# A change to a kernel

A Trainium2 kernel in raw Bass. Each change is traced through the code before it is run; then its result is given, and at the end why.

## The kernel

This version passes the check below. Parts that the changes do not touch are left out, as marked.

~~~python
from contextlib import ExitStack
import concourse.bass as bass
from concourse import mybir
F32 = mybir.dt.float32
I32 = mybir.dt.int32
ALU = mybir.AluOpType
ACT = mybir.ActivationFunctionType
X_AXIS = mybir.AxisListType.X
P = 128
LN_EPS = 1e-5
L2_EPS = 1e-12
QK_SCALE = 10.0
MASKED = -1.0e30
RSQRT_MAGIC = float(0x5F3759DF)
NORM_LINKS = 14
def ds(start, size):
    return bass.ds(start, size)
class Link:
    def __init__(self, engine, sem, base):
        self.engine, self.sem, self.base, self.n = engine, sem, base, 0
    def __call__(self, instruction):
        self.n += 1
        instruction.then_inc(self.sem, 1)
        self.engine.wait_ge(self.sem, self.base + self.n)
def sandwich_kernel(nc, x, w_qkv, w_out, ln_g, ln_b, Wq, Wk, Wv, q_scale, k_scale, Wo, gate_w, gate_b,
                    w1, b1, w2, b2, out):
    NB, S, E = x.shape
    ST = S // P
    NT = NB * ST
    H1 = 16
    D1 = E // H1
    H2, _, D2 = q_scale.shape
    NP = H2 * D2 // P
    NE, _, FF = w1.shape
    FC = FF // P
    assert E == P and ST == 2 and D2 * 2 == P and H2 == 2 * NP
# ... lines 37 to 40 left out
    with ctx:
        def sb(name, shape, dt=F32):
            return ctx.enter_context(nc.sbuf_tensor(name, shape, dt))
        def sem(name):
            return ctx.enter_context(nc.semaphore(name))
        bank = [ctx.enter_context(nc.psum_tensor(f"bank{i}", [P, 512], F32)) for i in range(8)]
        xres = sb("xres", [P, NT * P])
        hTres = sb("hTres", [P, NT * P])
        moe0 = sb("moe0", [P, NT * P])
        gates = sb("gates", [P, NT * NE])
        wqkv_sb = sb("wqkv_sb", [P, 3 * E])
        wout_sb = sb("wout_sb", [P, E])
        wq_sb = sb("wq_sb", [P, H2 * D2])
        wk_sb = sb("wk_sb", [P, H2 * D2])
        wv_sb = sb("wv_sb", [P, H2 * D2])
        wo_sb = sb("wo_sb", [P, NP, E])
        gw_sb = sb("gw_sb", [P, NE])
        w1_sb = sb("w1_sb", [P, NE, FF])
        w2_sb = sb("w2_sb", [P, NE * FC, E])
        b2_sb = sb("b2_sb", [NE, E])
        R_B1, R_QS, R_KS, R_G, R_B, R_GB = 0, NE * FC, NE * FC + NP, NE * FC + 2 * NP, NE * FC + 2 * NP + 1, NE * FC + 2 * NP + 2
        vrows = sb("vrows", [P, P])
        vcols = sb("vcols", [P, P])
        qks = sb("qks", [P, NP])
        gspread = sb("gspread", [P, 3, P])
        gnat = sb("gnat", [P, 2, P])
        gbnat = sb("gbnat", [P, NE])
        ident = sb("ident", [P, P])
        headmask = sb("headmask", [P, H1])
        causal = sb("causal", [P, 2, P])
        blockones = sb("blockones", [P, P])
        eps12 = sb("eps12", [P, 1])
# ... lines 73 to 80 left out
        xh = sb("xh", [P, ST, P])
        xT = sb("xT", [P, S])
        qT = sb("qT", [P, S])
        kT = sb("kT", [P, S])
        kz = sb("kz", [P, H1, S])
        vaug = sb("vaug", [P, ST, H1, D1 + 1])
        nmax = sb("nmax", [P, 4, ST])
        prob = sb("prob", [P, 3, ST, S])
        probT = sb("probT", [P, 2, ST, S])
        rsum = sb("rsum", [P, ST, H1])
        onat = sb("onat", [P, ST, P])
        oT = sb("oT", [P, S])
        tmp = sb("tmp", [P, CT, P])
# ... lines 94 to 111 stand in the diff
        glog = sb("glog", [P, ST, NE])
        gmx = sb("gmx", [P, ST])
        gsm = sb("gsm", [P, ST])
        gnorm = sb("gnorm", [P, ST, NE])
        gT = sb("gT", [NE, S])
        hid = sb("hid", [P, 2, FC, CW])
        acc = sb("acc", [P, CT, P])
        gch = sb("gch", [P, CT, NE])
        fin = sb("fin", [P, 2, CT, P])
        s_x, s_wa, s_wb, s_wc, s_vec, s_out = (sem(n) for n in ("s_x", "s_wa", "s_wb", "s_wc", "s_vec", "s_out"))
        s_vz, s_const, s_zero, s_vcol_ps, s_vcols, s_spread, s_nat_ps, s_nat = (
            sem(n) for n in ("s_vz", "s_const", "s_zero", "s_vcol_ps", "s_vcols", "s_spread", "s_nat_ps", "s_nat"))
        s_cst1 = sem("s_cst1")
        s_link = sem("s_link")
        a_xh, a_xT_ps, a_xT, a_qk_ps, a_v_ps, a_qT, a_kT, a_kz, a_v = (
# ... lines 127 to 136 stand in the diff
        block = ctx.enter_context(nc.Block())
        XQ = 4
        x_rows = x.rearrange("b (i p) e -> p (b i) e", p=P)
        out_rows = out.rearrange("b (i p) e -> p (b i) e", p=P)
        xres_t = xres[:, :].rearrange("p (t e) -> p t e", e=P)
        @block.sync
        def _(sp):
            sp.wait_ge(s_vz, 1)
            n = NT // XQ
            sp.dma_start(xres_t[:, 0:n, :], x_rows[:, 0:n, :]).then_inc(s_x, 16)
            sp.dma_start(wqkv_sb[:, :], w_qkv).then_inc(s_wa, 16)
# ... lines 148 to 150 left out
            sp.dma_start(vrows[R_B1:R_B1 + NE * FC, :], b1.rearrange("e (c f) -> (e c) f", f=P)).then_inc(s_vec, 16)
# ... lines 152 to 154 left out
            sp.dma_start(vrows[R_B:R_B + 1, :], ln_b.rearrange("(a d) -> a d", a=1)).then_inc(s_vec, 16)
            sp.dma_start(vrows[R_GB:R_GB + 1, 0:NE], gate_b.rearrange("(a d) -> a d", a=1)).then_inc(s_vec, 16)
            for w_sb, w in ((wq_sb, Wq), (wk_sb, Wk), (wv_sb, Wv), (gw_sb, gate_w), (b2_sb, b2)):
# ... lines 158 to 162 left out
            with sp.Fori(0, NCH // 2) as ii:
                for j in range(2):
                    sp.wait_ge(c_fin, ii * 2 + (j + 2))
                    sp.dma_start(out_rows[:, ds(ii * (2 * CT) + j * CT, CT), :], fin[:, j, :, :]).then_inc(s_out, 16)
            sp.wait_ge(s_out, 16 * (NCH + 1))
        @block.gpsimd
        def _(pool):
            pool.sem_inc(b_res, 1)
            nc.gpsimd.memset(vrows[:, :], 0.0).then_inc(s_vz, 1)
            nc.gpsimd.memset(ident[:, :], 0.0).then_inc(s_cst1, 1)
            nc.gpsimd.memset(headmask[:, :], 1.0).then_inc(s_cst1, 1)
            nc.gpsimd.memset(causal[:, :, :], 0.0).then_inc(s_cst1, 1)
            nc.gpsimd.memset(eps12[:, :], L2_EPS).then_inc(s_const, 1)
            pool.wait_ge(s_cst1, 3)
            nc.gpsimd.affine_select(out=ident[:, :], in_=ident[:, :], compare_op=ALU.not_equal, fill=1.0,
# ... lines 178 to 183 left out
            nc.gpsimd.affine_select(out=causal[:, 1, :], in_=causal[:, 1, :], compare_op=ALU.is_ge, fill=MASKED,
                                    base=0, pattern=[[-1, P]], channel_multiplier=1).then_inc(s_const, 1)
            pool.wait_ge(s_const, 6)
            HG = 4
            def mask_keys(b):
                pool.wait_ge(a_kT, b + 1)
                for j in range(H1 // HG):
                    nc.gpsimd.tensor_tensor(
                        kz[:, HG * j:HG * (j + 1), :],
                        kT[:, :].unsqueeze(1).broadcast_to([P, HG, S]),
                        headmask[:, HG * j:HG * (j + 1)].unsqueeze(2).broadcast_to([P, HG, S]),
# ... lines 195 to 203 stand in the diff
            nc.vector.memset(pad[:, carried[0] % 64:carried[0] % 64 + 1], 0.0)
        def rsqrt_steps(link, n, var, eps):
            v, t, i, a, y = (q[:, 0:n] for q in (rs_v, rs_t, rs_i, rs_a, rs_y))
            link(nc.vector.tensor_scalar_add(v, var, eps))
            link(nc.vector.tensor_single_scalar(t, v.bitcast(I32), 1, ALU.arith_shift_right))
            link(nc.vector.tensor_scalar(i, t, -1.0, RSQRT_MAGIC, ALU.mult, ALU.add))
            guess = i.bitcast(F32)
            for step in range(3):
                yy = guess if step == 0 else y
                link(nc.vector.tensor_tensor(a, yy, yy, ALU.mult))
                link(nc.vector.scalar_tensor_tensor(a, a, -0.5, v, ALU.mult, ALU.mult))
                link(nc.vector.scalar_tensor_tensor(y, a, 1.5, yy, ALU.add, ALU.mult))
        def norm_stats(link, tiles):
            n = len(tiles)
            for i, tile in enumerate(tiles):
                last = nc.vector.bn_stats(bst[:, i, :], tile)
            link(last)
            carry_wait()
            for i in range(n):
                last = nc.vector.bn_aggr(mv[:, i, :], bst[:, i, :])
            link(last)
            rsqrt_steps(link, n, mv[:, 0:n, 1], LN_EPS)
        def normalize(dst, src, i):
            return nc.vector.tensor_scalar(dst, src, mv[:, i, 0:1], rs_y[:, i:i + 1], ALU.subtract, ALU.mult)
        SB, TB = bank[0:3], bank[3:5]
# ... lines 229 to 237 stand in the diff
        def _(pe):
            pe.sem_inc(c_e, 1)
            pe.wait_ge(s_const, 6)
            pe.wait_ge(s_vec, 16 * 6)
            nc.tensor.transpose(bank[0][:, 0:P], vrows[:, :], ident[:, :]).then_inc(s_vcol_ps, 1)
            pe.wait_ge(s_spread, 1)
            for i in range(3):
                last = nc.tensor.transpose(bank[1][:, i * P:(i + 1) * P], gspread[:, i, :], ident[:, :])
            last.then_inc(s_nat_ps, 1)
            pe.wait_ge(s_nat, 1)
            pe.wait_ge(s_wa, 32)
            def a_turn_x(b):
                pe.wait_ge(a_xh, b + 1)
                for i in range(ST):
                    last = nc.tensor.transpose(VX[:, (ST + i) * P:(ST + i + 1) * P], xh[:, i, :], ident[:, :])
# ... lines 253 to 261 left out
            def a_batch(b, last_batch):
                pe.wait_ge(a_qT, b + 1)
                for k in range(H1 + 3):
# ... lines 265 to 274 left out
                    if 0 <= h < H1:
# ... lines 276 to 278 left out
                        for j in range(ST):
                            for i in range(ST):
                                last = nc.tensor.transpose(TB[h % 2][:, j * S + i * P:j * S + (i + 1) * P],
                                                           prob[:, h % 3, i, j * P:(j + 1) * P], ident[:, :])
# ... lines 283 to 293 left out
                if not last_batch:
                    a_turn_x(b + 1)
                pe.wait_ge(a_onat, b + 1)
                for i in range(ST):
                    last = nc.tensor.transpose(TB[0][:, i * P:(i + 1) * P], onat[:, i, :], ident[:, :])
                last.then_inc(a_oT_ps, 1)
                if not last_batch:
                    a_project(b + 1)
                pe.wait_ge(a_oT, b + 1)
                for i in range(ST):
                    last = nc.tensor.matmul(TB[1][:, i * P:(i + 1) * P], oT[:, i * P:(i + 1) * P], wout_sb[:, :],
                                            start=True, stop=True)
                last.then_inc(a_y, 1)
            a_turn_x(0)
            a_project(0)
            with pe.Fori(0, NB - 1) as b:
                a_batch(b, False)
            a_batch(NB - 1, True)
            pe.wait_ge(s_wb, 16 * 6)
# ... lines 313 to 380 stand in the diff
                        for p in range(NP):
# ... lines 382 to 449 stand in the diff
            pe.wait_ge(b_gbs, NB + 1)
            pe.wait_ge(b_exp, NB * H2)
            def c_up(ch, e):
                for c in range(FC):
                    if e >= 1:
                        pe.wait_ge(c_hid, ch * (NE * FC) + ((e - 1) * FC + c + 1))
                    nc.tensor.matmul(HB[c][:, :], w1_sb[:, e, c * P:(c + 1) * P], hTres[:, ds(ch * CW, CW)],
                                     start=True, stop=True).then_inc(c_h, 1)
            def c_down(ch, e):
                pe.wait_ge(c_hid, ch * (NE * FC) + (e + 1) * FC)
                if e >= 2:
                    pe.wait_ge(c_acc, ch * NE + e)
                else:
                    pe.wait_ge(c_acc, ch * NE + 1)
# ... lines 464 to 468 left out
            with pe.Fori(0, NCH) as ch:
                for e in range(NE + 1):
                    if e < NE:
# ... lines 472 to 475 left out
        def _(act):
            act.sem_inc(b_gbs, 1)
            nc.scalar.preload_act_table_set("natural_log_exp_and_others")
            def a_load_batch(b):
                act.wait_ge(a_xT_ps, b + 1)
                nc.scalar.copy(xT[:, :], VX[:, S:2 * S]).then_inc(a_xT, 1)
            def a_load_qk(b):
                act.wait_ge(a_qk_ps, b + 1)
                nc.scalar.copy(kT[:, :], QK[:, S:2 * S]).then_inc(a_kT, 1)
                nc.scalar.mul(qT[:, :], QK[:, 0:S], float(D1) ** -0.5).then_inc(a_qT, 1)
            def a_batch(b, last_batch):
                for k in range(H1):
# ... lines 488 to 490 left out
                    for i in range(ST):
                        last = nc.scalar.activation(prob[:, k % 3, i, :], SB[k % 3][:, i * S:(i + 1) * S], ACT.Exp,
                                                    bias=nmax[:, k % 4, i:i + 1], scale=1.0)
                    last.then_inc(a_exp, 1)
                if not last_batch:
                    a_load_batch(b + 1)
                act.wait_ge(a_oT_ps, b + 1)
                nc.scalar.copy(oT[:, :], TB[0][:, 0:S]).then_inc(a_oT, 1)
                if not last_batch:
                    a_load_qk(b + 1)
            a_load_batch(0)
            a_load_qk(0)
            with act.Fori(0, NB - 1) as b:
                a_batch(b, False)
# ... lines 505 to 577 stand in the diff
                for e in range(NE):
                    for c in range(FC):
                        act.wait_ge(c_h, ch * (NE * FC) + (e * FC + c + 1))
                        if c == 0:
                            act.wait_ge(c_e, ch * NE + max(e, 1))
                        nc.scalar.activation(hid[:, e % 2, c, :], HB[c][:, :], ACT.Gelu_apprx_tanh,
                                             bias=vcols[:, R_B1 + e * FC + c:R_B1 + e * FC + c + 1],
                                             scale=1.0).then_inc(c_hid, 1)
        @block.vector
        def _(dve):
            link0 = Link(dve, s_link, 0)
# ... lines 589 to 595 stand in the diff
            nc.vector.memset(blockones[D2:P, D2:P], 1.0).then_inc(s_const, 1)
            dve.wait_ge(s_vcol_ps, 1)
            link0(nc.vector.tensor_copy(vcols[:, :], bank[0][:, 0:P]))
            nc.vector.scalar_tensor_tensor(qks[:, :], vcols[:, R_QS:R_QS + NP], QK_SCALE, vcols[:, R_KS:R_KS + NP],
                                           ALU.mult, ALU.mult)
            for i, r in enumerate((R_G, R_B, R_GB)):
                last = nc.vector.tensor_copy(gspread[:, i, :], vcols[:, r:r + 1].broadcast_to([P, P]))
            last.then_inc(s_spread, 1)
            dve.wait_ge(s_nat_ps, 1)
            nc.vector.tensor_copy(gnat[:, :, :], bank[1][:, 0:2 * P].rearrange("p (a d) -> p a d", a=2))
            link0(nc.vector.tensor_copy(gbnat[:, :], bank[1][:, 2 * P:2 * P + NE]))
            nc.vector.tensor_copy(gbnat[:, 0:1], gbnat[:, 0:1]).then_inc(s_nat, 1)
            def x_tile(b, i):
                return xres[:, ds((b * ST + i) * P, P)]
            def a_norm_x(b, link):
                norm_stats(link, [x_tile(b, i) for i in range(ST)])
                for i in range(ST):
                    last = normalize(xh[:, i, :], x_tile(b, i), i)
# ... lines 614 to 624 left out
            def a_batch(b, link, last_batch):
                for k in range(H1 + 2):
# ... lines 627 to 634 left out
                    if k == 8 and not last_batch:
                        a_norm_x(b + 1, link)
                dve.wait_ge(a_pv, b * H1 + H1)
                link(nc.vector.reciprocal(rsum[:, :, :], O1[:, :, :, D1]))
                nc.vector.tensor_tensor(onat[:, :, :].rearrange("p i (h d) -> p i h d", h=H1), O1[:, :, :, 0:D1],
                                        rsum[:, :, :].unsqueeze(3).broadcast_to([P, ST, H1, D1]), ALU.mult
                                        ).then_inc(a_onat, 1)
                dve.wait_ge(a_y, b + 1)
                norm_stats(link, [TB[1][:, i * P:(i + 1) * P] for i in range(ST)])
                for i in range(ST):
                    last = normalize(tmp[:, i, :], TB[1][:, i * P:(i + 1) * P], i)
                link(last)
                for i in range(ST):
                    last = nc.vector.tensor_tensor(x_tile(b, i), x_tile(b, i), tmp[:, i, :], ALU.add)
# ... lines 649 to 652 left out
            A_LINKS = 2 * NORM_LINKS + 2
            with dve.Fori(0, NB - 1) as b:
                link = Link(dve, a_link, b * A_LINKS)
                a_batch(b, link, False)
                assert link.n == A_LINKS, link.n
            link = Link(dve, a_link, (NB - 1) * A_LINKS)
            a_batch(NB - 1, link, True)
            dve.wait_ge(a_ydone, NB + 1)
            def b_norm_x(b, link):
                norm_stats(link, [x_tile(b, i) for i in range(ST)])
                for i in range(ST):
                    last = normalize(tmp[:, i, :], x_tile(b, i), i)
                link(last)
                norm_stats(link, [tmp[:, i, :] for i in range(ST)])
# ... lines 667 to 720 stand in the diff
                                            gmx[:, :].unsqueeze(2).broadcast_to([P, ST, NE]), ALU.subtract).then_inc(b_glog, 1)
                    dve.wait_ge(b_gexp, b + 1)
                    link(nc.vector.tensor_reduce(gsm[:, :], gnorm[:, :, :], X_AXIS, ALU.add))
                    link(nc.vector.reciprocal(gmx[:, :], gsm[:, :]))
                    link(nc.vector.tensor_tensor(gnorm[:, :, :], gnorm[:, :, :],
                                                 gmx[:, :].unsqueeze(2).broadcast_to([P, ST, NE]), ALU.mult))
                    nc.vector.tensor_copy(gates[:, ds(b * (ST * NE), ST * NE)],
                                          gnorm[:, :, :].rearrange("p i e -> p (i e)")).then_inc(b_gate, 1)
            def b_batch(b, link, first, last_batch):
# ... lines 730 to 754 stand in the diff
            with dve.Fori(1, NB - 1) as b:
                link = Link(dve, b_link, (b - 1) * B_LINKS + n_first)
                b_batch(b, link, False, False)
# ... lines 758 to 766 stand in the diff
            def c_chunk(ch, half, link):
                dve.wait_ge(c_fin, ch + 1)
                nc.vector.tensor_copy(gch[:, :, :], gates[:, ds(ch * (CT * NE), CT * NE)].rearrange("p (i e) -> p i e", i=CT))
                link(nc.vector.tensor_copy(acc[:, :, :], moe0[:, ds(ch * CW, CW)].rearrange("p (i d) -> p i d", i=CT)))
                for e in range(NE):
                    dve.wait_ge(c_e, ch * NE + (e + 2))
                    for i in range(CT):
                        last = nc.vector.scalar_tensor_tensor(acc[:, i, :], EB[e % 2][:, i * P:(i + 1) * P],
                                                              gch[:, i, e:e + 1], acc[:, i, :], ALU.mult, ALU.add)
                    last.then_inc(c_acc, 1)
                    dve.wait_ge(c_acc, ch * NE + (e + 2))
                norm_stats(link, [acc[:, i, :] for i in range(CT)])
                for i in range(CT):
                    last = normalize(tmp[:, i, :], acc[:, i, :], i)
                link(last)
                link(nc.vector.tensor_tensor(acc[:, :, :], tmp[:, :, :],
                                             gnat[:, 0:1, :].broadcast_to([P, CT, P]), ALU.mult))
                link(nc.vector.tensor_tensor(tmp[:, :, :], acc[:, :, :],
                                             gnat[:, 1:2, :].broadcast_to([P, CT, P]), ALU.add))
                norm_stats(link, [tmp[:, i, :] for i in range(CT)])
                for i in range(CT):
                    last = normalize(acc[:, i, :], tmp[:, i, :], i)
                link(last)
                return nc.vector.tensor_tensor(fin[:, half, :, :], acc[:, :, :],
                                               xres[:, ds(ch * CW, CW)].rearrange("p (i d) -> p i d", i=CT), ALU.add)
            C_LINKS = 2 * NORM_LINKS + 5
            with dve.Fori(0, NCH // 2) as ii:
# ... lines 794 to 818 left out
~~~

## The check

Each version is built for the chip and then run in the instruction-level simulator with its race detector on. The run must end, and the outputs must be finite and agree with the reference within bounds. A version can fail by a data race, a semaphore race, a deadlock, NaN or inf, wrong values, a read of memory that it has not written, or a refusal by the build. The simulator fills memory that was never written with NaN and refuses most reads of bytes that still belong to an earlier tile.

## Change 1, to the kernel above

~~~diff
--- before.py
+++ after.py
@@ -94,18 +94,15 @@
         hT = sb("hT", [P, S])
         qTs = sb("qTs", [P, 2, S])
         sq = sb("sq", [P, 2, S])
-        rk = sb("rk", [P, S])
-        lq = sb("lq", [P, 4])
-        rq = sb("rq", [P, 4])
-        nrq = sb("nrq", [P, 2, ST, 2])
+        rr = sb("rr", [P, 2, S])
         kpair = sb("kpair", [P, 2, 2, S])
-        vpair = sb("vpair", [P, 4, ST, 2, D2 + 1])
+        vpair = sb("vpair", [P, 4, ST, P])
         smask = sb("smask", [P, 4, 3 * P])
         nmax2 = sb("nmax2", [P, 4, ST])
         prob2 = sb("prob2", [P, 4, 3 * P])
-        prob2T = sb("prob2T", [P, 2, 3 * P])
-        rsum2 = sb("rsum2", [P, ST, 2])
-        onat2 = sb("onat2", [P, ST, P])
+        prob2T = sb("prob2T", [P, 2, 2, 3 * P])
+        sums = sb("sums", [P, 2, 2, ST])
+        rblk = sb("rblk", [P, 2, 2, 3])
         oT2 = sb("oT2", [P, NP, S])
         h2n = sb("h2n", [P, ST, P])
         h2T = sb("h2T", [P, S])
@@ -127,10 +124,10 @@
             sem("a_" + n) for n in ("xh", "xT_ps", "xT", "qk_ps", "v_ps", "qT", "kT", "kz", "v"))
         a_s, a_nmax, a_exp, a_t, a_pT, a_pv, a_onat, a_oT_ps, a_oT, a_y, a_ydone, a_link = (
             sem("a_" + n) for n in ("s", "nmax", "exp", "t", "pT", "pv", "onat", "oT_ps", "oT", "y", "ydone", "link"))
-        b_xh, b_hT_ps, b_hT, b_qk_ps, b_sq, b_q, b_kn_ps, b_rk, b_lq, b_rq, b_nrq, b_k, b_v_ps, b_v = (
-            sem("b_" + n) for n in ("xh", "hT_ps", "hT", "qk_ps", "sq", "q", "kn_ps", "rk", "lq", "rq", "nrq", "k", "v_ps", "v"))
-        b_s, b_m, b_exp, b_t, b_pT, b_pv, b_onat, b_oT_ps, b_oT, b_y, b_link, b_l1 = (
-            sem("b_" + n) for n in ("s", "m", "exp", "t", "pT", "pv", "onat", "oT_ps", "oT", "y", "link", "l1"))
+        b_xh, b_hT_ps, b_hT, b_qk_ps, b_sq, b_n_ps, b_ln, b_rr, b_k, b_v_ps, b_v = (
+            sem("b_" + n) for n in ("xh", "hT_ps", "hT", "qk_ps", "sq", "n_ps", "ln", "rr", "k", "v_ps", "v"))
+        b_s, b_m, b_exp, b_rec, b_pn, b_t, b_pT, b_pv, b_oT, b_y, b_link, b_l1 = (
+            sem("b_" + n) for n in ("s", "m", "exp", "rec", "pn", "t", "pT", "pv", "oT", "y", "link", "l1"))
         b_h2n, b_h2T_ps, b_h2T, b_gl, b_glog, b_gexp, b_gate, b_gT_ps, b_gT, b_gb, b_gbs, b_res = (
             sem("b_" + n) for n in ("h2n", "h2T_ps", "h2T", "gl", "glog", "gexp", "gate", "gT_ps", "gT", "gb", "gbs", "res"))
         c_h, c_hid, c_e, c_acc, c_link, c_fin = (sem("c_" + n) for n in ("h", "hid", "e", "acc", "link", "fin"))
@@ -195,9 +192,23 @@
                         ALU.mult).then_inc(a_kz, 1)
             with pool.Fori(0, NB) as b:
                 mask_keys(b)
-            with pool.Fori(0, NB) as b:
+            def b_normalize(b, p):
+                pool.wait_ge(b_rec, b * NP + (p + 1))
+                for t in range(2):
+                    pr = prob2[:, (2 * p + t) % 4, :].rearrange("q (n s) -> q n s", n=3)
+                    nc.gpsimd.tensor_tensor(pr, pr, rblk[:, p % 2, t, :].unsqueeze(2).broadcast_to([P, 3, P]),
+                                            ALU.mult).then_inc(b_pn, 1)
+            def b_keep_input(b):
                 pool.wait_ge(b_h2T, b + 1)
                 nc.gpsimd.tensor_copy(hTres[:, ds(b * S, S)], h2T[:, :]).then_inc(b_res, 1)
+            for p in range(NP):
+                b_normalize(0, p)
+            with pool.Fori(1, NB) as b:
+                for p in range(NP):
+                    b_normalize(b, p)
+                    if p == 3:
+                        b_keep_input(b - 1)
+            b_keep_input(NB - 1)
         carried = [0]
         def carry_wait():
             carried[0] += 1
@@ -229,9 +240,7 @@
         QK, VX, OB = bank[5], bank[6], bank[7]
         O1 = OB[:, 0:ST * H1 * (D1 + 1)].rearrange("p (i h d) -> p i h d", i=ST, h=H1)
         S2, T2 = bank[0:2], bank[3:5]
-        QK2, VN2, OB2, Y2 = bank[5], bank[6], bank[7], bank[2]
-        O2 = OB2[:, 0:ST * 2 * (D2 + 1)].rearrange("p (i h d) -> p i h d", i=ST, h=2)
-        QN2 = T2[0][:, 3 * P:3 * P + 4]
+        QK2, N2, OV2, Y2 = bank[5], bank[6], bank[7], bank[2]
         HB, EB = bank[0:4], bank[4:6]
         BLOCKS = ((0, 0), (1, 0), (1, 1))
         @block.tensor
@@ -313,68 +322,57 @@
             def b_turn_x(b, first):
                 pe.wait_ge(b_xh, b + 1)
                 if not first:
-                    pe.wait_ge(b_gbs, b)
-                for i in range(ST):
-                    last = nc.tensor.transpose(Y2[:, (ST + i) * P:(ST + i + 1) * P], xh[:, i, :], ident[:, :])
+                    pe.wait_ge(b_gT, b - 1)
+                for i in range(ST):
+                    last = nc.tensor.transpose(Y2[:, i * P:(i + 1) * P], xh[:, i, :], ident[:, :])
                 last.then_inc(b_hT_ps, 1)
             def b_project_qk(b, p):
                 if p == 0:
                     pe.wait_ge(b_hT, b + 1)
-                pe.wait_ge(b_q, b * NP + p)
                 pe.wait_ge(b_k, b * NP + p)
                 w = slice(p * P, (p + 1) * P)
                 nc.tensor.matmul(QK2[:, 0:S], wq_sb[:, w], hT[:, :], start=True, stop=True)
                 nc.tensor.matmul(QK2[:, S:2 * S], wk_sb[:, w], hT[:, :], start=True, stop=True).then_inc(b_qk_ps, 1)
-            def b_project_v(b, p):
-                for i in range(ST):
-                    last = nc.tensor.matmul(VN2[:, i * P:(i + 1) * P], hT[:, i * P:(i + 1) * P],
+            def b_project_v(b, p, early):
+                if not early:
+                    pe.wait_ge(b_oT, b * NP + (p - 3))
+                for i in range(ST):
+                    last = nc.tensor.matmul(OV2[:, S + i * P:S + (i + 1) * P], hT[:, i * P:(i + 1) * P],
                                             wv_sb[:, p * P:(p + 1) * P], start=True, stop=True)
                 last.then_inc(b_v_ps, 1)
             def b_norms(b, p):
                 pe.wait_ge(b_sq, b * NP + (p + 1))
-                for i in range(ST):
-                    nc.tensor.matmul(QN2[:, 2 * i:2 * i + 2], sq[:, 0, i * P:(i + 1) * P], blockones[:, 0:P:D2],
-                                     start=True, stop=True)
-                nc.tensor.matmul(VN2[:, S:2 * S], blockones[:, :], sq[:, 1, :], start=True, stop=True).then_inc(b_kn_ps, 1)
-            def b_scores(b, p, first):
-                pe.wait_ge(b_q, b * NP + (p + 1))
-                pe.wait_ge(b_k, b * NP + (p + 1))
+                nc.tensor.matmul(N2[:, :], blockones[:, :], sq[:, :, :].rearrange("p a s -> p (a s)"),
+                                 start=True, stop=True).then_inc(b_n_ps, 1)
+            def b_scores(b, p, t, first):
+                h = 2 * p + t
+                if h >= 2 or not first:
+                    pe.wait_ge(b_m, b * H2 + (h - 1))
+                nc.tensor.matmul(S2[t][:, 0:P], qTs[:, p % 2, 0:P], kpair[:, p % 2, t, 0:P], start=True, stop=True)
+                nc.tensor.matmul(S2[t][:, P:3 * P], qTs[:, p % 2, P:2 * P], kpair[:, p % 2, t, :],
+                                 start=True, stop=True).then_inc(b_s, 1)
+            def b_turn_probs(b, p, first):
                 for t in range(2):
                     h = 2 * p + t
-                    if h >= 2 or not first:
-                        pe.wait_ge(b_m, b * H2 + (h - 1))
-                    nc.tensor.matmul(S2[t][:, 0:P], qTs[:, p % 2, 0:P], kpair[:, p % 2, t, 0:P], start=True, stop=True)
-                    nc.tensor.matmul(S2[t][:, P:3 * P], qTs[:, p % 2, P:2 * P], kpair[:, p % 2, t, :],
-                                     start=True, stop=True).then_inc(b_s, 1)
-            def b_turn_probs(b, p, more):
-                if more:
-                    pe.wait_ge(b_lq, b * (2 * NP) + 2 * (p + 2))
-                for t in range(2):
-                    h = 2 * p + t
-                    pe.wait_ge(b_exp, b * H2 + (h + 1))
+                    pe.wait_ge(b_pn, b * H2 + (h + 1))
+                    if t == 0 and not first:
+                        pe.wait_ge(b_pT, b * H2 + h)
                     for n in range(3):
                         last = nc.tensor.transpose(T2[t][:, n * P:(n + 1) * P], prob2[:, h % 4, n * P:(n + 1) * P],
                                                    ident[:, :])
                     last.then_inc(b_t, 1)
-            def b_values(b, p):
-                pe.wait_ge(b_v, b * NP + (p + 1))
-                for t in range(2):
-                    h = 2 * p + t
-                    pe.wait_ge(b_pT, b * H2 + (h + 1))
-                    if t == 0:
-                        pe.wait_ge(b_oT, b * NP + p)
-                    for n, (i, j) in enumerate(BLOCKS):
-                        last = nc.tensor.matmul(O2[:, i, t, :], prob2T[:, t, n * P:(n + 1) * P], vpair[:, p % 4, j, t, :],
-                                                start=(j == 0), stop=(j == i))
+            def b_values(b, p, first):
+                if not first:
+                    pe.wait_ge(b_oT, b * NP + p)
+                pe.wait_ge(b_pT, b * H2 + 2 * (p + 1))
+                for j in range(ST):
+                    for t in range(2):
+                        last = nc.tensor.matmul(OV2[t * D2:(t + 1) * D2, j * P:S], vpair[:, p % 4, j, t * D2:(t + 1) * D2],
+                                                prob2T[:, p % 2, t, 2 * j * P:(2 + j) * P], start=(j == 0), stop=(j == 1))
                 last.then_inc(b_pv, 1)
-            def b_turn_out(b, p):
-                pe.wait_ge(b_onat, b * NP + (p + 1))
-                for i in range(ST):
-                    last = nc.tensor.transpose(OB2[:, i * P:(i + 1) * P], onat2[:, i, :], ident[:, :])
-                last.then_inc(b_oT_ps, 1)
-            YN = Y2[:, 2 * P:4 * P]
+            YN = Y2[:, 0:S]
             def b_epilogue(b, step):
-                if step == 0:
+                if step == 2:
                     pe.wait_ge(b_oT, b * NP + NP)
                     pe.wait_ge(b_gbs, b + 1)
                     for i in range(ST):
@@ -382,68 +380,68 @@
                             last = nc.tensor.matmul(YN[:, i * P:(i + 1) * P], oT2[:, p, i * P:(i + 1) * P], wo_sb[:, p, :],
                                                     start=(p == 0), stop=(p == NP - 1))
                     last.then_inc(b_y, 1)
-                if step == 1:
+                if step == 3:
                     pe.wait_ge(b_h2n, b + 1)
                     for i in range(ST):
                         last = nc.tensor.transpose(YN[:, i * P:(i + 1) * P], h2n[:, i, :], ident[:, :])
                     last.then_inc(b_h2T_ps, 1)
-                if step == 2:
+                if step == 4:
                     pe.wait_ge(b_h2T, b + 1)
                     for i in range(ST):
                         last = nc.tensor.matmul(YN[:, i * NE:(i + 1) * NE], h2T[:, i * P:(i + 1) * P], gw_sb[:, :],
                                                 start=True, stop=True)
                     last.then_inc(b_gl, 1)
-                if step == 3:
+                if step == 5:
                     pe.wait_ge(b_gate, b + 1)
                     for i in range(ST):
                         last = nc.tensor.transpose(YN[0:NE, i * P:(i + 1) * P], gnorm[:, i, :], ident[:, :])
                     last.then_inc(b_gT_ps, 1)
-                if step == 4:
+                if step == 7:
                     pe.wait_ge(b_gT, b + 1)
                     for i in range(ST):
                         last = nc.tensor.matmul(YN[:, i * P:(i + 1) * P], gT[:, i * P:(i + 1) * P], b2_sb[:, :],
                                                 start=True, stop=True)
                     last.then_inc(b_gb, 1)
+            def back(b, p, n):
+                return (b, p - n) if p >= n else (b - 1, p - n + NP)
             def b_batch(b, first, last_batch):
                 for p in range(NP):
                     more = p < NP - 1 or not last_batch
                     nb, np_ = (b, p + 1) if p < NP - 1 else (b + 1, 0)
                     if more:
                         b_project_qk(nb, np_)
-                    b_scores(b, p, first)
-                    before = p >= 1 or not first
-                    pb, pp = (b, p - 1) if p >= 1 else (b - 1, NP - 1)
-                    if before:
-                        b_turn_probs(pb, pp, True)
-                    if p >= 2:
-                        b_turn_out(b, p - 2)
-                    elif not first:
-                        b_turn_out(b - 1, NP - 2 + p)
+                    else:
+                        pe.wait_ge(b_k, b * NP + (p + 1))
+                    b_scores(b, p, 0, first)
                     if more:
-                        b_project_v(nb, np_)
-                    if before:
-                        pe.wait_ge(b_pT, pb * H2 + 2 * (pp + 1))
-                    if more:
+                        b_project_v(nb, np_, first and p < 3)
                         b_norms(nb, np_)
-                    if before:
-                        b_values(pb, pp)
-                    if not first and 1 <= p <= 5:
-                        b_epilogue(b - 1, p - 1)
+                    b_scores(b, p, 1, first)
+                    if not first or p >= 1:
+                        b_turn_probs(*back(b, p, 1), first and p == 1)
+                    if not first or p >= 2:
+                        if more:
+                            pe.wait_ge(b_v, nb * NP + (np_ + 1))
+                        b_values(*back(b, p, 2), first and p == 2)
+                    if not first:
+                        b_epilogue(b - 1, p)
                     if p == NP - 2 and not last_batch:
                         b_turn_x(b + 1, first)
             b_turn_x(0, True)
-            b_project_qk(0, 0)
-            b_project_v(0, 0)
+            b_project_qk0 = slice(0, P)
+            pe.wait_ge(b_hT, 1)
+            nc.tensor.matmul(QK2[:, 0:S], wq_sb[:, b_project_qk0], hT[:, :], start=True, stop=True)
+            nc.tensor.matmul(QK2[:, S:2 * S], wk_sb[:, b_project_qk0], hT[:, :], start=True, stop=True).then_inc(b_qk_ps, 1)
+            b_project_v(0, 0, True)
             b_norms(0, 0)
             b_batch(0, True, False)
             with pe.Fori(1, NB - 1) as b:
                 b_batch(b, False, False)
             b_batch(NB - 1, False, True)
             b_turn_probs(NB - 1, NP - 1, False)
-            b_turn_out(NB - 1, NP - 2)
-            b_values(NB - 1, NP - 1)
-            b_turn_out(NB - 1, NP - 1)
-            for step in range(5):
+            b_values(NB - 1, NP - 2, False)
+            b_values(NB - 1, NP - 1, False)
+            for step in range(NP):
                 b_epilogue(NB - 1, step)
             pe.wait_ge(s_wc, 32)
             pe.wait_ge(b_res, NB + 1)
@@ -505,73 +503,73 @@
             a_batch(NB - 1, True)
             def b_turned_x(b):
                 act.wait_ge(b_hT_ps, b + 1)
-                nc.scalar.activation(hT[:, :], Y2[:, S:2 * S], ACT.Identity, bias=vcols[:, R_B:R_B + 1],
+                nc.scalar.activation(hT[:, :], Y2[:, 0:S], ACT.Identity, bias=vcols[:, R_B:R_B + 1],
                                      scale=vcols[:, R_G:R_G + 1]).then_inc(b_hT, 1)
-            def b_qk(b, p):
+            def b_out(b, p, first):
+                if p == 0 and not first:
+                    act.wait_ge(b_y, b)
+                act.wait_ge(b_pv, b * NP + (p + 1))
+                nc.scalar.copy(oT2[:, p, :], OV2[:, 0:S]).then_inc(b_oT, 1)
+            def b_squares(b, p):
                 act.wait_ge(b_qk_ps, b * NP + (p + 1))
                 nc.scalar.activation(sq[:, :, :], QK2[:, :].rearrange("p (a s) -> p a s", a=2), ACT.Square).then_inc(b_sq, 1)
-                nc.scalar.activation(qTs[:, p % 2, :], QK2[:, 0:S], ACT.Copy, scale=qks[:, p:p + 1]).then_inc(b_q, 1)
             def b_norms(b, p):
-                act.wait_ge(b_kn_ps, b * NP + (p + 1))
-                nc.scalar.activation(rk[:, :], VN2[:, S:2 * S], ACT.Ln, bias=eps12[:, :], scale=1.0).then_inc(b_lq, 1)
-                nc.scalar.activation(lq[:, :], QN2, ACT.Ln, bias=eps12[:, :], scale=1.0).then_inc(b_lq, 1)
-                act.wait_ge(b_lq, b * (2 * NP) + 2 * (p + 1))
-                nc.scalar.activation(rk[:, :], rk[:, :], ACT.Exp, scale=-0.5).then_inc(b_rk, 1)
-                nc.scalar.activation(rq[:, :], lq[:, :], ACT.Exp, scale=-0.5).then_inc(b_rq, 1)
+                act.wait_ge(b_v_ps, b * NP + (p + 1))
+                nc.scalar.copy(vpair[:, p % 4, :, :], OV2[:, S:2 * S].rearrange("p (j d) -> p j d", j=ST)).then_inc(b_v, 1)
+                act.wait_ge(b_n_ps, b * NP + (p + 1))
+                norm = rr[:, :, :].rearrange("p a s -> p (a s)")
+                nc.scalar.activation(norm, N2[:, :], ACT.Ln, bias=eps12[:, :], scale=1.0).then_inc(b_ln, 1)
+                act.wait_ge(b_ln, b * NP + (p + 1))
+                nc.scalar.activation(norm, norm, ACT.Exp, scale=-0.5).then_inc(b_rr, 1)
             def b_exp_pair(b, p):
                 for t in range(2):
                     h = 2 * p + t
                     act.wait_ge(b_m, b * H2 + (h + 1))
                     nc.scalar.activation(prob2[:, h % 4, 0:P], smask[:, h % 4, 0:P], ACT.Exp,
-                                         bias=nmax2[:, h % 4, 0:1], scale=-1.0)
+                                         bias=nmax2[:, h % 4, 0:1], scale=-1.0, accum_out=sums[:, p % 2, t, 0:1])
                     nc.scalar.activation(prob2[:, h % 4, P:3 * P], smask[:, h % 4, P:3 * P], ACT.Exp,
-                                         bias=nmax2[:, h % 4, 1:2], scale=-1.0).then_inc(b_exp, 1)
-            def b_out(b, p):
-                act.wait_ge(b_oT_ps, b * NP + (p + 1))
-                nc.scalar.copy(oT2[:, p, :], OB2[:, 0:S]).then_inc(b_oT, 1)
+                                         bias=nmax2[:, h % 4, 1:2], scale=-1.0, accum_out=sums[:, p % 2, t, 1:2]
+                                         ).then_inc(b_exp, 1)
             def b_epilogue(b, step):
-                if step == 1:
+                if step == 3:
                     act.wait_ge(b_h2T_ps, b + 1)
                     act.wait_ge(b_res, b + 1)
-                    nc.scalar.activation(h2T[:, :], Y2[:, S:2 * S], ACT.Identity, bias=vcols[:, R_B:R_B + 1],
+                    nc.scalar.activation(h2T[:, :], Y2[:, 0:S], ACT.Identity, bias=vcols[:, R_B:R_B + 1],
                                          scale=vcols[:, R_G:R_G + 1]).then_inc(b_h2T, 1)
-                if step == 2:
+                if step == 4:
                     act.wait_ge(b_glog, b + 1)
                     nc.scalar.activation(gnorm[:, :, :], glog[:, :, :], ACT.Exp).then_inc(b_gexp, 1)
-                if step == 3:
+                if step == 5:
                     act.wait_ge(b_gT_ps, b + 1)
-                    nc.scalar.copy(gT[:, :], Y2[0:NE, S:2 * S]).then_inc(b_gT, 1)
-                if step == 4:
+                    nc.scalar.copy(gT[:, :], Y2[0:NE, 0:S]).then_inc(b_gT, 1)
+                if step == 7:
                     act.wait_ge(b_gb, b + 1)
-                    nc.scalar.copy(moe0[:, ds(b * S, S)], Y2[:, S:2 * S]).then_inc(b_gbs, 1)
+                    nc.scalar.copy(moe0[:, ds(b * S, S)], Y2[:, 0:S]).then_inc(b_gbs, 1)
             def b_batch(b, first, last_batch):
                 for p in range(NP):
                     more = p < NP - 1 or not last_batch
                     nb, np_ = (b, p + 1) if p < NP - 1 else (b + 1, 0)
+                    if not first or p >= 3:
+                        b_out(*((b, p - 3) if p >= 3 else (b - 1, p - 3 + NP)), first)
                     if more:
-                        b_qk(nb, np_)
-                    if p >= 2:
-                        b_out(b, p - 2)
-                    elif not first:
-                        b_out(b - 1, NP - 2 + p)
+                        b_squares(nb, np_)
+                        b_norms(nb, np_)
                     b_exp_pair(b, p)
-                    if more:
-                        b_norms(nb, np_)
-                    if not first and 1 <= p <= 5:
-                        b_epilogue(b - 1, p - 1)
+                    if not first:
+                        b_epilogue(b - 1, p)
                     if p == NP - 2 and not last_batch:
                         b_turned_x(b + 1)
             act.wait_ge(s_nat, 1)
             b_turned_x(0)
-            b_qk(0, 0)
+            b_squares(0, 0)
             b_norms(0, 0)
             b_batch(0, True, False)
             with act.Fori(1, NB - 1) as b:
                 b_batch(b, False, False)
             b_batch(NB - 1, False, True)
-            b_out(NB - 1, NP - 2)
-            b_out(NB - 1, NP - 1)
-            for step in range(5):
+            for p in range(NP - 3, NP):
+                b_out(NB - 1, p, False)
+            for step in range(NP):
                 b_epilogue(NB - 1, step)
             nc.scalar.preload_act_table_set("gelu_apprx_tanh_and_others")
             with act.Fori(0, NCH) as ch:
@@ -589,7 +587,6 @@
             for credit in (a_ydone, c_acc, c_fin):
                 dve.sem_inc(credit, 1)
             nc.vector.memset(vaug[:, :, :, D1:D1 + 1], 1.0)
-            nc.vector.memset(vpair[:, :, :, :, D2:D2 + 1], 1.0)
             nc.vector.memset(blockones[:, :], 0.0)
             link0(nc.vector.memset(kpair[:, :, :, :], 0.0))
             nc.vector.memset(blockones[0:D2, 0:D2], 1.0).then_inc(s_const, 1)
@@ -667,54 +664,41 @@
                 for i in range(ST):
                     last = normalize(xh[:, i, :], tmp[:, i, :], i)
                 last.then_inc(b_xh, 1)
-            def b_keys(b, p):
-                dve.wait_ge(b_lq, b * (2 * NP) + 2 * (p + 1))
-                nc.vector.tensor_copy(vpair[:, p % 4, :, :, 0:D2],
-                                      VN2[:, 0:S].rearrange("p (i h d) -> p i h d", i=ST, h=2)).then_inc(b_v, 1)
-                dve.wait_ge(b_rk, b * NP + (p + 1))
-                dve.wait_ge(b_rq, b * NP + (p + 1))
-                nc.vector.tensor_scalar_mul(nrq[:, p % 2, :, :], rq[:, :].rearrange("p (i t) -> p i t", i=ST), -1.0
-                                            ).then_inc(b_nrq, 1)
+            def b_normalize_qk(b, p):
+                dve.wait_ge(b_rr, b * NP + (p + 1))
+                nc.vector.scalar_tensor_tensor(qTs[:, p % 2, :], QK2[:, 0:S], qks[:, p:p + 1], rr[:, 0, :], ALU.mult, ALU.mult)
                 for t in range(2):
                     r = slice(t * D2, (t + 1) * D2)
-                    last = nc.vector.tensor_tensor(kpair[r, p % 2, t, :], QK2[r, S:2 * S], rk[r, :], ALU.mult)
+                    last = nc.vector.tensor_tensor(kpair[r, p % 2, t, :], QK2[r, S:2 * S], rr[r, 1, :], ALU.mult)
                 last.then_inc(b_k, 1)
-            def b_maxes(b, p):
-                dve.wait_ge(b_nrq, b * NP + (p + 1))
-                for t in range(2):
-                    h = 2 * p + t
-                    dve.wait_ge(b_s, b * H2 + (h + 1))
-                    carry_wait()
-                    nc.vector.tensor_tensor_reduce(
-                        out=smask[:, h % 4, 0:P], in0=S2[t][:, 0:P], in1=causal[:, 1, :],
-                        scale=nrq[:, p % 2, 0, t:t + 1], scalar=3.0e38, op0=ALU.add, op1=ALU.min,
-                        accum_out=nmax2[:, h % 4, 0:1])
-                    nc.vector.tensor_tensor_reduce(
-                        out=smask[:, h % 4, P:3 * P], in0=S2[t][:, P:3 * P], in1=causal[:, :, :].rearrange("p a s -> p (a s)"),
-                        scale=nrq[:, p % 2, 1, t:t + 1], scalar=3.0e38, op0=ALU.add, op1=ALU.min,
-                        accum_out=nmax2[:, h % 4, 1:2]).then_inc(b_m, 1)
+            def b_maxes(b, p, t):
+                h = 2 * p + t
+                dve.wait_ge(b_s, b * H2 + (h + 1))
+                carry_wait()
+                nc.vector.tensor_tensor_reduce(
+                    out=smask[:, h % 4, 0:P], in0=S2[t][:, 0:P], in1=causal[:, 1, :],
+                    scale=-1.0, scalar=3.0e38, op0=ALU.add, op1=ALU.min, accum_out=nmax2[:, h % 4, 0:1])
+                nc.vector.tensor_tensor_reduce(
+                    out=smask[:, h % 4, P:3 * P], in0=S2[t][:, P:3 * P], in1=causal[:, :, :].rearrange("p a s -> p (a s)"),
+                    scale=-1.0, scalar=3.0e38, op0=ALU.add, op1=ALU.min, accum_out=nmax2[:, h % 4, 1:2]).then_inc(b_m, 1)
+            def b_sums(b, p):
+                dve.wait_ge(b_exp, b * H2 + 2 * (p + 1))
+                nc.vector.reciprocal(rblk[:, p % 2, :, 0:2], sums[:, p % 2, :, :])
+                nc.vector.reciprocal(rblk[:, p % 2, :, 2:3], sums[:, p % 2, :, 1:2]).then_inc(b_rec, 1)
             def b_turned(b, p):
                 for t in range(2):
-                    h = 2 * p + t
-                    dve.wait_ge(b_t, b * H2 + (h + 1))
-                    nc.vector.tensor_copy(prob2T[:, t, :], T2[t][:, 0:3 * P]).then_inc(b_pT, 1)
-            def b_onat_pair(b, p, link):
-                dve.wait_ge(b_pv, b * NP + (p + 1))
-                link(nc.vector.reciprocal(rsum2[:, :, :], O2[:, :, :, D2]))
-                dve.wait_ge(b_oT_ps, b * NP + p)
-                nc.vector.tensor_tensor(onat2[:, :, :].rearrange("p i (h d) -> p i h d", h=2), O2[:, :, :, 0:D2],
-                                        rsum2[:, :, :].unsqueeze(3).broadcast_to([P, ST, 2, D2]), ALU.mult
-                                        ).then_inc(b_onat, 1)
+                    dve.wait_ge(b_t, b * H2 + (2 * p + t + 1))
+                    nc.vector.tensor_copy(prob2T[:, p % 2, t, :], T2[t][:, 0:3 * P]).then_inc(b_pT, 1)
             def b_epilogue(b, step, link):
-                if step == 0:
+                if step == 2:
                     dve.wait_ge(b_y, b + 1)
-                    norm_stats(link, [Y2[:, S + i * P:S + (i + 1) * P] for i in range(ST)])
+                    norm_stats(link, [Y2[:, i * P:(i + 1) * P] for i in range(ST)])
                     for i in range(ST):
-                        last = normalize(h2n[:, i, :], Y2[:, S + i * P:S + (i + 1) * P], i)
+                        last = normalize(h2n[:, i, :], Y2[:, i * P:(i + 1) * P], i)
                     last.then_inc(b_h2n, 1)
-                if step == 2:
+                if step == 4:
                     dve.wait_ge(b_gl, b + 1)
-                    link(nc.vector.tensor_tensor(glog[:, :, :], Y2[:, S:S + ST * NE].rearrange("p (i e) -> p i e", i=ST),
+                    link(nc.vector.tensor_tensor(glog[:, :, :], Y2[:, 0:ST * NE].rearrange("p (i e) -> p i e", i=ST),
                                                  gbnat[:, :].unsqueeze(1).broadcast_to([P, ST, NE]), ALU.add))
                     link(nc.vector.tensor_reduce(gmx[:, :], glog[:, :, :], X_AXIS, ALU.max))
                     nc.vector.tensor_tensor(glog[:, :, :], glog[:, :, :],
@@ -730,25 +714,23 @@
                 for p in range(NP):
                     more = p < NP - 1 or not last_batch
                     nb, np_ = (b, p + 1) if p < NP - 1 else (b + 1, 0)
-                    b_maxes(b, p)
-                    if p >= 1:
-                        b_turned(b, p - 1)
-                    elif not first:
-                        b_turned(b - 1, NP - 1)
+                    pb, pp = (b, p - 1) if p >= 1 else (b - 1, NP - 1)
+                    b_maxes(b, p, 0)
+                    if not first or p >= 1:
+                        b_sums(pb, pp)
+                    b_maxes(b, p, 1)
                     if more:
-                        b_keys(nb, np_)
-                    if p >= 1:
-                        b_onat_pair(b, p - 1, link)
-                    elif not first:
-                        b_onat_pair(b - 1, NP - 1, link)
-                    if not first and 1 <= p <= 5:
-                        b_epilogue(b - 1, p - 1, link)
-                    if p == 4 and not last_batch:
+                        b_normalize_qk(nb, np_)
+                    if not first or p >= 1:
+                        b_turned(pb, pp)
+                    if not first:
+                        b_epilogue(b - 1, p, link)
+                    if p == 3 and not last_batch:
                         b_norm_x(b + 1, link)
             b_norm_x(0, link0)
-            b_keys(0, 0)
-            n_first = (NP - 1) + (2 * NORM_LINKS + 1)
-            B_LINKS = n_first + 1 + (NORM_LINKS + 5)
+            b_normalize_qk(0, 0)
+            n_first = 2 * NORM_LINKS + 1
+            B_LINKS = n_first + (NORM_LINKS + 5)
             link = Link(dve, b_link, 0)
             b_batch(0, link, True, False)
             assert link.n == n_first, link.n
@@ -758,9 +740,9 @@
                 assert link.n == B_LINKS, (link.n, B_LINKS)
             link = Link(dve, b_link, (NB - 2) * B_LINKS + n_first)
             b_batch(NB - 1, link, False, True)
+            b_sums(NB - 1, NP - 1)
             b_turned(NB - 1, NP - 1)
-            b_onat_pair(NB - 1, NP - 1, link)
-            for step in range(5):
+            for step in range(NP):
                 b_epilogue(NB - 1, step, link)
             dve.wait_ge(b_gbs, NB + 1)
             dve.wait_ge(b_gate, NB)
~~~

### Trace

1. Hunks in order.
 - Buffers: `rk, lq, rq, nrq, rsum2, onat2` go. `rr`, `sums`, `rblk` come. `vpair` loses its ones column and `prob2T` gains a pair slot.
 - Semaphores: `b_q, b_kn_ps, b_rk, b_lq, b_rq, b_nrq, b_onat, b_oT_ps` go. `b_n_ps, b_ln, b_rr, b_rec, b_pn` come.
 - Pool: `b_normalize` scales `prob2` in place, and `b_keep_input` moves inside.
 - Banks: `N2` = 6, `OV2` = 7 (output in columns 0:256, V in 256:512), `Y2` = 2 now in columns 0:S.
 - TensorE: new order, `b_values` writes a transposed output, and epilogue steps are 2, 3, 4, 5, 7.
 - ScalarE: `b_out`, `b_squares`, `b_norms`, sums by `accum_out`.
 - VectorE: `b_normalize_qk`, `b_maxes` per head, `b_sums`, link counts, tail.
 Epilogue step 7 in `range(NP)` needs NP of at least 8. Line 32's shapes are arguments, so NP = 8 and H2 = 16 are used below.

2. Names. Does anything still use a removed name? Phase C waits on `b_exp` and `b_gbs`, both kept. Among the printed lines no reader of `b_q`, `b_lq`, `b_onat` or `QN2` remains.

3. q/k path. TensorE `b_project_qk(np_)` waits `b_k >= b*NP + p`. At loop p=0 that is `b_k >= 1`. `b_k` comes after VectorE's read of QK2 and rr for pair 0, which waited `b_rr`, which follows ScalarE's square, V copy, Ln and Exp. So QK2, N2, sq and rr are free for pair 1, and `b_scores(0,0)` has its qTs and kpair. On the last trip the `else` waits `b_k >= b*8+8`. The in-place Exp waits `b_ln`. N2 is 512 fp32 columns, exactly one bank.

4. qTs/kpair slots: VectorE at trip p writes slot (p+1)%2, last read by `b_scores(p-1)`. `b_maxes(p,1)` has already waited `b_s`, which TensorE posts later in program order, and the Trainium skill states matmuls complete in order. Operand legality: QK2 is the only PSUM input. For t=1 both inputs start at partition 64, and only rr is an SBUF tensor, so the two-SBUF-quadrant hang does not apply.

5. Bank 7. Can `b_project_v` write while ScalarE reads? For first, p=0,1,2, early is True and no output has been read yet. The preceding V copy is covered by `b_k` (step 3). At p=2 `b_values(0,0)` follows `wait_ge(b_v, 4)`. At p=3 np_=4 waits `b_oT >= 1`, which `b_out(0,0)` posts on its third-trip turn after `b_pv >= 1`. At p=7 of batch 0: nb=1, np_=0 waits 8-3=5, and `b_out(0,4)` gives 5. A middle batch gives the same with b*8 added. In the tail, `b_values(6)` waits +6, met by `b_out(5)` after `b_pv` of pair 5 at p=7, and `b_values(7)` waits +7. Every ScalarE read is separated from the next write.

6. `b_values` arithmetic. j=0 streams `prob2T[..., 0:256]`, blocks (0,0) and (1,0), into columns 0:256. j=1 streams 256:384, block (1,1), into 128:256. Does a start clear the other head's bits? t=0 writes quadrants 0-1 and t=1 quadrants 2-3, and the Trainium skill makes the clear per bank and written quadrant. Both starts precede both accumulations, so j=1 adds. V's cleared bits are harmless, since V was copied. Columns 0:128 never see a `stop=True`. The Trainium skill says last_mm has no observable effect, and the synchronised read is allowed. Whether the simulator objects is not settled by that, so a little doubt stays. M=64 at partition 64 is a valid column tile.

7. Softmax scaling. `sums[...,0]` belongs to queries 0 and `[...,1]` to queries 1. `rblk` = (1/s0, 1/s1, 1/s1) matches BLOCKS' query rows. Output rows come out as features t*64+d, just what oT2 held after the old transpose. The former scale was -rq with unnormalised q. Now q carries `rr` and scale is -1.0, so the score is equal. Each row holds its maximum, so its sum is at least 1 and the reciprocal is finite.

8. Rings.
 - sums[p%2]: rewritten by `b_exp_pair(p+2)`, which waits `b_m` posted after VectorE's `b_sums(p)`.
 - smask and nmax2 slots: `b_maxes(p+2)` follows `b_sums(p)`, which waited `b_exp`.
 - rblk: `b_sums(p+2)` follows `b_turned(p)`, which waited `b_t`, after `b_pn`.
 - prob2: `b_exp_pair(p+2)` waits `b_m`, from `b_s`, which TensorE issues after transposing pair p, itself after `b_pn`.
 - prob2T[p%2]: `b_turned(p+2)` waits `b_t(p+2)`, after `b_values(p)`.
 - vpair[p%4]: the slot of p+1 was read at trip p-1, before `b_v_ps`.
 - T2: turning pair p waits `b_pT >= b*16+2p`, which only the very first pair skips.

9. Pool: each instruction reads and writes its own partitions, in SBUF only, so the warning about cores reading one another's partitions is not met.

10. Bank 2. TensorE at (b,6) waits `b_gT >= b`, which epilogue(b-1,5) reaches on ScalarE. Could step 7 overwrite the turned x? At (b,7) `b_project_qk` first waits `b_hT >= b+2`. Next batch's step 2 waits `b_gbs >= b+1`, with the initial credit, so the previous moe0 copy is done. Step 3 waits `b_h2n`, step 4 `b_h2T`, step 5 `b_gate`. hT is overwritten only after `b_hT_ps`, which follows `b_project_v(b,7)` in TensorE order.

11. oT2: `b_out(b,0)` waits `b_y >= b`, from step 2 at (b,2). That step waits `b_oT >= b*8`, met by `b_out(b-1,7)` at ScalarE (b,2), whose `b_pv` came from TensorE (b,1).

12. Cycles. Trip p: TensorE posts `b_s` for head 0. VectorE takes maxes 0 and sums(p-1), whose `b_exp` belongs to ScalarE's previous trip. ScalarE does b_out, squares and norms before exp, so `b_sq` and `b_v` do not wait on this trip's `b_m`. TensorE's turn waits `b_pn`, from sums at this trip, before any wait for `b_t`. Step 4: VectorE waits `b_gexp`, ScalarE reaches it after exp_pair(b,4), whose `b_m` is already posted. Pool's keep_input(b-1) needs ScalarE (b,3), whose `b_res >= b` was met one batch earlier. Tail: sums(7), pn, turned(7), values and outs run in order.

13. Links: norm 14. n_first = 29, from b_norm_x at p==3. A full batch adds 14+5 = 19, matching the constant. The last base (NB-2)*48+29 follows.

14. Space: prob2T grows 3 KiB, rr adds 1 KiB over the removed rk, onat2 frees 1 KiB. The total cannot be formed because shapes are left out.

15. Weighing: no unordered access, cycle or wrong index was found. The riskiest new access is the shared bank 7, closed by `pe.wait_ge(b_oT, b * NP + (p - 3))` together with the `b_v` wait before `b_values`. Remaining doubt lies in the unstopped columns and the ScalarE `accum_out`. The forecast is a pass.

Verdict before the run: it passes the check (chance of passing: 83 in 100).

### Result

The version passed the check.

## Why change 1 passed

A near version failed with a data race:

~~~text
RaceCondition: Single-core race (core 0)
WRITE(oT2) without proper synchronization with prior op READ(oT2) which is PE instruction #2929, but this WRITE is only synchronized with PE instructions through #2928.
Prior Instruction I-1107 :  PE Matmult wait:S[b_gbs]>=R[PE_PE___fori_966_i_snap_969] out=[dt.float32@bank2_set:[[512, 128], [1, 128]]] in=[dt.float32@wo_sb_set:[[1024, 128], [1, 128]], dt.float32@oT2_set:[[2048, 128], [1, 128]]] start_tensor_calc=True stop_tensor_calc=False tile_size=(128, 128) tile_position=(0, 0) 
[cut]
~~~

From that version to this one:

~~~diff
--- before.py
+++ after.py
@@ -506,5 +506,7 @@
                 nc.scalar.activation(hT[:, :], Y2[:, 0:S], ACT.Identity, bias=vcols[:, R_B:R_B + 1],
                                      scale=vcols[:, R_G:R_G + 1]).then_inc(b_hT, 1)
-            def b_out(b, p):
+            def b_out(b, p, first):
+                if p == 0 and not first:
+                    act.wait_ge(b_y, b)
                 act.wait_ge(b_pv, b * NP + (p + 1))
                 nc.scalar.copy(oT2[:, p, :], OV2[:, 0:S]).then_inc(b_oT, 1)
@@ -549,5 +551,5 @@
                     nb, np_ = (b, p + 1) if p < NP - 1 else (b + 1, 0)
                     if not first or p >= 3:
-                        b_out(*((b, p - 3) if p >= 3 else (b - 1, p - 3 + NP)))
+                        b_out(*((b, p - 3) if p >= 3 else (b - 1, p - 3 + NP)), first)
                     if more:
                         b_squares(nb, np_)
@@ -567,5 +569,5 @@
             b_batch(NB - 1, False, True)
             for p in range(NP - 3, NP):
-                b_out(NB - 1, p)
+                b_out(NB - 1, p, False)
             for step in range(NP):
                 b_epilogue(NB - 1, step)
~~~

The place that could most easily break is the reuse of `oT2` across batches. TensorE runs the output projection of batch b-1, which reads every `oT2[:, p, ...]`, in `b_epilogue(b - 1, p)` at trip (b,2). In the same trip, but earlier, `b_values(*back(b, p, 2), ...)` runs pair 0 of batch b and posts `b_pv` = b*NP+1. ScalarE's `b_out(b, 0)` at p == 3 needs only that count before it writes `oT2[:, 0, :]`, so `b_pv` does not cover the projection.

The line that covers it is `act.wait_ge(b_y, b)`, guarded by `if p == 0 and not first:`. `b_y` reaches b on the projection's last matmul. Later pairs follow on ScalarE in program order.

The near version lacks only this wait. Its message names a WRITE of `oT2` against PE #2929, synchronised only through #2928. The printed prior instruction waits on `b_gbs`, reads `wo_sb` and `oT2`, and writes bank2, so it is a projection matmul. #2928 is likely the last matmul of `b_values`. The writing instruction is cut, so `b_out` is likely.

In the earlier kernel the projection ran at p == 1 and `b_turn_out(b, 0)` at p == 2, so the wait on `b_oT_ps` ordered the copy. The need for an order comes from the code and the message.

The trace in hindsight. The forecast was right. Step 11 decided it: it names `b_y >= b`, the projection at (b,2) and `b_oT >= b*8`, and all three recount correctly. Step 12's order and step 13's counts (29, 19, 48 in all) also hold. 

Step 15 ranks bank 7 as the riskiest access. Its closures hold, but the near run points at `oT2`. The trace did not say that `b_pv` alone falls short.

The result settles, for the simulator only, the doubts about columns 0:128 without `stop=True` and about `accum_out`; that the buffers fit, whose total step 14 could not form because of left-out lines, is settled by the build. None of this was run on a chip.

To carry over. When a change moves a reader later in one engine's order than the increment that releases the buffer's next writer, check that something still orders this writer behind the reader's last instruction, such as a wait on a semaphore posted by that instruction or by a later compute instruction of its engine.
